# A change to a kernel

A Trainium2 kernel in Tile. Each change is traced through the code before it is run; then its result is given, and at the end why.

## The kernel

This version passes the check below. Lines that stand in the diff are not repeated here, as marked.

~~~python
# ... lines 1 to 4 stand in the diff
from concourse import mybir
# ... lines 6 to 18 stand in the diff
    tc: tile.TileContext,
    x: bass.AP,
# ... lines 21 to 27 stand in the diff
    nc = tc.nc
    B, L, D = x.shape
    NF = ffn_w.shape[0]
    C = D // P
# ... lines 32 to 313 stand in the diff
    import concourse.bacc as bacc
    from concourse.bass_utils import run_bass_kernel_spmd
    given = {k.removeprefix("L0_cond_"): np.asarray(a) for k, a in inputs.items()}
    x = given["x"]
    D = x.shape[2]
# ... lines 319 to 336 stand in the diff
        ),
    }
    arrays = {f"in_{k}": np.ascontiguousarray(a) for k, a in arrays.items()}
    nc = bacc.Bacc("TRN2", target_bir_lowering=False, num_devices=1)
    args = [
        nc.dram_tensor(k, a.shape, mybir.dt.from_np(a.dtype), kind="ExternalInput").ap() for k, a in arrays.items()
    ]
    args.append(nc.dram_tensor("out", x.shape, F32, kind="ExternalOutput").ap())
    with tile.TileContext(nc) as tc:
        tile_cond_transformer_block(tc, *args)
    return run_bass_kernel_spmd(nc, [arrays], core_ids=[0]).results[0]["out"]
~~~

## The check

Each version is built for the chip and then run in the instruction-level simulator with its race detector on. The run must end, and the outputs must be finite and agree with the reference within bounds. A version can fail by a data race, a semaphore race, a deadlock, NaN or inf, wrong values, a read of memory that it has not written, or a refusal by the build. The simulator fills memory that was never written with NaN and refuses most reads of bytes that still belong to an earlier tile. Tile gives a tile its slot at its first write; tiles of one tag take their slots in the order in which the code first writes them, while other ready work may be reordered; a deadlock over slots is found when the kernel is built.

## Change 1, to the kernel above

~~~diff
--- before.py
+++ after.py
@@ -1,4 +1,5 @@
 import math
+from collections import deque
 from contextlib import ExitStack
 import concourse.bass as bass
 import concourse.tile as tile
@@ -6,13 +7,19 @@
 from concourse.masks import make_identity
 from concourse._compat import with_exitstack
 F32 = mybir.dt.float32
+F32R = mybir.dt.float32r
+I32 = mybir.dt.int32
 AF = mybir.ActivationFunctionType
 ALU = mybir.AluOpType
 AX = mybir.AxisListType
 PSUM = bass.MemoryType.PSUM
+DRAM = bass.MemoryType.DRAM
 P = 128
 EPS = 1e-6
 N_HEADS = 16
+NB = 512
+def raw(ap):
+    return ap.bitcast(F32)
 @with_exitstack
 def tile_cond_transformer_block(
     ctx: ExitStack,
@@ -21,7 +28,8 @@
     cond_t: bass.AP,
     mod_w: bass.AP,
     mod_b: bass.AP,
-    attn_w: bass.AP,
+    qk_w: bass.AP,
+    vo_w: bass.AP,
     ffn_w: bass.AP,
     out: bass.AP,
 ):
@@ -32,282 +40,476 @@
     DH = D // N_HEADS
     HG = P // DH
     T = L // P
+    NH = L // NB
+    TB = NB // P
     NT = B * T
-    NB = 512
-    NH = L // NB
     SCALE = 1.0 / math.sqrt(DH)
+    KROWS = 3 * DH
     const = ctx.enter_context(tc.tile_pool(name="const", bufs=1))
-    xpool = ctx.enter_context(tc.tile_pool(name="xpool", bufs=1))
+    dram = ctx.enter_context(tc.tile_pool(name="dram", bufs=1, space=DRAM))
     ident = const.tile([P, P], F32, tag="ident", name="ident")
     make_identity(nc, ident)
-    eps = const.tile([P, 1], F32, tag="eps", name="eps")
-    nc.vector.memset(eps, EPS)
-    ssq = const.tile([P, 2, NT], F32, tag="ssq", name="ssq")
-    inv = const.tile([P, 2, NT], F32, tag="inv", name="inv")
+    ones = const.tile([P, DH], F32, tag="ones", name="ones")
+    nc.vector.memset(ones, 1.0)
     mod = const.tile([P, 4 * C, B], F32, tag="mod", name="mod")
-    xs = [xpool.tile([P, D], F32, tag=f"x{t}", name=f"x{t}") for t in range(NT)]
+    def dram_tile(shape, name: str):
+        return dram.tile(shape, F32, tag=name, name=name)
+    x1_d = [dram_tile([P, D], f"x1d{t}") for t in range(NT)]
+    ffn_d = [dram_tile([P, 2, 3 * D], f"ffnd{f}") for f in range(NF)]
     def x_rows(ap: bass.AP, t: int):
         return ap[t // T, (t % T) * P : (t % T + 1) * P, :]
-    def square_sum(norm: int, t: int, scratch):
-        nc.scalar.activation(scratch, xs[t], AF.Square, accum_out=ssq[:, norm, t : t + 1])
-    def inverse_rms(norm: int, b: int):
-        cols = inv[:, norm, b * T : (b + 1) * T]
-        nc.scalar.activation(cols, ssq[:, norm, b * T : (b + 1) * T], AF.Sqrt, bias=eps, scale=1.0 / D)
-        nc.vector.reciprocal(cols, cols)
-    def normed(norm: int, t: int, sb, ps, dst, col: int):
+    def split(hi, lo, src, eng=None):
+        nc.scalar.copy(hi, src)
+        (eng or nc.vector).tensor_tensor(lo, src, raw(hi), ALU.subtract)
+    def inverse_rms(sb, ssq, name: str):
+        n = ssq.shape[1]
+        v, r, w = (sb.tile([P, n], F32, tag=f"rs{k}", name=f"{name}_{k}", bufs=2) for k in range(3))
+        nc.vector.tensor_scalar(v, ssq, 1.0 / D, EPS, ALU.mult, ALU.add)
+        half = w.bitcast(I32)
+        nc.vector.tensor_scalar(half, v.bitcast(I32), 1, None, ALU.logical_shift_right)
+        nc.vector.tensor_scalar(r.bitcast(I32), half, -1.0, float(0x5F3759DF), ALU.mult, ALU.add)
+        for _ in range(4):
+            nc.vector.tensor_tensor(w, r, r, ALU.mult)
+            nc.vector.tensor_tensor(w, w, v, ALU.mult)
+            nc.vector.tensor_scalar(w, w, -0.5, 1.5, ALU.mult, ALU.add)
+            nc.vector.tensor_tensor(r, r, w, ALU.mult)
+        return r
+    def normed(sb, ps, norm: int, t: int, xt, inv, yh, yl, col: int):
         b = t // T
         xn = sb.tile([P, D], F32, tag="xn", name=f"xn{norm}_{t}", bufs=2)
-        nc.vector.tensor_scalar_mul(xn, xs[t], inv[:, norm, t : t + 1])
+        nc.vector.tensor_scalar_mul(xn, xt, inv)
         pt = ps.tile([P, NB], F32, tag="w", name=f"pn{norm}_{t}")
         for c in range(C):
             nc.tensor.transpose(pt[:, c * P : (c + 1) * P], xn[:, c * P : (c + 1) * P], ident)
+        y = sb.tile([P, C, P], F32, tag="y32", name=f"y{norm}_{t}", bufs=2)
         for c in range(C):
             nc.vector.tensor_scalar(
-                dst[:, c, col : col + P],
+                y[:, c, :],
                 pt[:, c * P : (c + 1) * P],
                 mod[:, 2 * norm * C + c, b : b + 1],
                 mod[:, (2 * norm + 1) * C + c, b : b + 1],
                 ALU.mult,
                 ALU.add,
             )
+        split(yh[:, :, col : col + P], yl[:, :, col : col + P], y)
+    def three(out_ap, wh, wl, mh, ml, first: bool, last: bool):
+        nc.tensor.matmul(out_ap, wl, mh, start=first, stop=False)
+        nc.tensor.matmul(out_ap, wh, ml, start=False, stop=False)
+        nc.tensor.matmul(out_ap, wh, mh, start=False, stop=last)
     with ExitStack() as phase:
-        wpool = phase.enter_context(tc.tile_pool(name="wpool", bufs=1))
         sb = phase.enter_context(tc.tile_pool(name="sb", bufs=2))
-        ps = phase.enter_context(tc.tile_pool(name="ps", bufs=3, space=PSUM))
-        ps_sc = phase.enter_context(tc.tile_pool(name="ps_sc", bufs=2, space=PSUM))
+        ps = phase.enter_context(tc.tile_pool(name="ps", bufs=2, space=PSUM))
+        ps_st = phase.enter_context(tc.tile_pool(name="ps_st", bufs=3, space=PSUM))
+        ps_s = phase.enter_context(tc.tile_pool(name="ps_s", bufs=2, space=PSUM))
         ps_av = phase.enter_context(tc.tile_pool(name="ps_av", bufs=1, space=PSUM))
-        wq, wk, wv, wo = (wpool.tile([P, C, D], F32, tag=f"w{i}", name=f"w{i}") for i in range(4))
-        condT = const.tile([P, B], F32, tag="condT", name="condT")
-        modw = sb.tile([P, 4 * D], F32, tag="v", name="modw", bufs=1)
-        modb = const.tile([P, 4 * C], F32, tag="modb", name="modb")
+        kst = [sb.tile([P, HG, L], F32R, tag=f"kst{i}", name=f"kst{i}", bufs=1) for i in range(2)]
+        for k in kst:
+            nc.gpsimd.memset(raw(k[KROWS : KROWS + 1]), 1.0)
+        qk_d, o_d, v_d = {}, {}, {}
+        for b in range(B):
+            for h in range(NH):
+                o_d[b, h] = dram_tile([P, C, 2, NB], f"od{b}_{h}")
+                for hg in range(C):
+                    for which in range(2):
+                        qk_d[b, hg, which, h] = dram_tile([2, DH, HG, NB], f"qkd{b}_{hg}_{which}_{h}")
+            v_d[b] = dram_tile([P, T, D], f"vd{b}")
+        wqk_d = {(i, hg): dram_tile([P, 2 * D], f"wqkd{i}_{hg}") for i in range(2) for hg in range(C)}
+        wvo_d = {i: dram_tile([P, 2, C * D], f"wvod{i}") for i in range(2)}
+        condT = sb.tile([P, B], F32, tag="condT", name="condT", bufs=1)
+        modw = sb.tile([P, 4 * D], F32, tag="wvo", name="modw", bufs=1)
+        modb = sb.tile([P, 4 * C], F32, tag="modb", name="modb", bufs=1)
         nc.scalar.dma_start(out=condT, in_=cond_t)
         nc.scalar.dma_start(out=modb, in_=mod_b)
         nc.scalar.dma_start(out=modw, in_=mod_w)
-        for t in range(T):
-            nc.sync.dma_start(out=xs[t], in_=x_rows(x, t))
-        for i, w in ((2, wv), (0, wq), (1, wk), (3, wo)):
-            nc.scalar.dma_start(out=w, in_=attn_w[i])
-        for t in range(T, NT):
-            nc.sync.dma_start(out=xs[t], in_=x_rows(x, t))
         pm = ps.tile([P, 4 * C, B], F32, tag="w", name="pm")
         for j in range(4 * C):
             nc.tensor.matmul(pm[:, j, :], modw[:, j * P : (j + 1) * P], condT, start=True, stop=True)
         nc.vector.tensor_tensor(mod, pm, modb.unsqueeze(2).to_broadcast([P, 4 * C, B]), ALU.add)
-        yT, v, qk, oT = {}, {}, {}, {}
-        def norm1_stat(b: int, t: int):
-            scratch = sb.tile([P, D], F32, tag="xn", name=f"sq1_{b}_{t}", bufs=2)
-            square_sum(0, b * T + t, scratch)
-        def norm1_tile(b: int, t: int):
-            if t == 0:
-                yT[b] = sb.tile([P, C, L], F32, tag="yT", name=f"yT{b}", bufs=1)
-            normed(0, b * T + t, sb, ps, yT[b], t * P)
-        def project_qk(b: int, hg: int, which: int, half: int):
-            if (which, half) == (0, 0):
-                qk[b, hg] = sb.tile([P, 2, L], F32, tag="qk", name=f"qk{b}_{hg}", bufs=2)
-            w = (wq, wk)[which]
-            pp = ps.tile([P, NB], F32, tag="w", name=f"pqk{b}_{hg}_{which}_{half}")
-            for c in range(C):
+        made = set()
+        def weights_qk(i: int, hg: int, name: str):
+            wt = sb.tile([P, 2, C, P], F32R, tag="wqk", name=f"wqk{name}", bufs=3)
+            flat = wt.rearrange("p s c m -> p (s c m)")
+            if (i, hg) in made:
+                nc.sync.dma_start(out=raw(flat), in_=wqk_d[i, hg])
+            else:
+                made.add((i, hg))
+                st = sb.tile([P, D], F32, tag="stage", name=f"st{name}", bufs=2)
+                nc.sync.dma_start(out=st, in_=qk_w[i, hg])
+                split(flat[:, :D], flat[:, D:], st)
+                nc.sync.dma_start(out=wqk_d[i, hg], in_=raw(flat))
+            return wt
+        def weights_vo(i: int, name: str):
+            wt = sb.tile([P, 2, C, D], F32R, tag="wvo", name=f"wvo{name}", bufs=1)
+            flat = wt.rearrange("p s c m -> p s (c m)")
+            if i in made:
+                nc.sync.dma_start(out=raw(flat), in_=wvo_d[i])
+            else:
+                made.add(i)
+                for c in range(C):
+                    st = sb.tile([P, D], F32, tag="stage", name=f"st{name}_{c}", bufs=2)
+                    nc.sync.dma_start(out=st, in_=vo_w[i, c])
+                    split(wt[:, 0, c], wt[:, 1, c], st)
+                nc.sync.dma_start(out=wvo_d[i], in_=raw(flat))
+            return wt
+        yT = {}
+        def norm_block(b: int, h: int):
+            xt, inv = {}, {}
+            def stat():
+                ssq = sb.tile([P, TB], F32, tag="ssq", name=f"ssq1_{b}_{h}")
+                for i in range(TB):
+                    t = b * T + h * TB + i
+                    xt[i] = sb.tile([P, D], F32, tag="xt", name=f"xt{t}", bufs=TB)
+                    nc.sync.dma_start(out=xt[i], in_=x_rows(x, t))
+                    scr = sb.tile([P, D], F32, tag="xn", name=f"sq1_{t}", bufs=2)
+                    nc.scalar.activation(scr, xt[i], AF.Square, accum_out=ssq[:, i : i + 1])
+                inv[0] = inverse_rms(sb, ssq, f"ir1_{b}_{h}")
+            def one(i: int):
+                if i == 0:
+                    yT[b, h] = sb.tile([P, 2, C, NB], F32R, tag="yT", name=f"yT{b}_{h}", bufs=2)
+                y = yT[b, h]
+                normed(sb, ps, 0, b * T + h * TB + i, xt[i], inv[0][:, i : i + 1], y[:, 0], y[:, 1], i * P)
+            return [stat] + [lambda i=i: one(i) for i in range(TB)]
+        def project_qk(b: int, hg: int, which: int, h: int, shared):
+            got = {}
+            def half(k: int):
+                if k == 0:
+                    if which not in shared:
+                        shared[which] = weights_qk(which, hg, f"{b}_{hg}_{which}_{h}")
+                    got["pp"] = ps.tile([P, NB], F32, tag="w", name=f"pqk{b}_{hg}_{which}_{h}")
+                pp, wt, y = got["pp"], shared[which], yT[b, h]
+                for c in (2 * k, 2 * k + 1):
+                    three(pp, wt[:, 0, c], wt[:, 1, c], y[:, 0, c], y[:, 1, c], c == 0, c == C - 1)
+                if k == 1:
+                    e = sb.tile([P, 2, NB], F32R, tag="qke", name=f"qke{b}_{hg}_{which}_{h}")
+                    scale = 1.0 if which else SCALE
+                    nc.scalar.mul(e[:, 0], pp, scale)
+                    nc.vector.scalar_tensor_tensor(e[:, 1], pp, scale, raw(e[:, 0]), ALU.mult, ALU.subtract)
+                    for j in range(HG):
+                        nc.sync.dma_start(
+                            out=qk_d[b, hg, which, h][:, :, j, :].rearrange("s p n -> p s n"),
+                            in_=raw(e[j * DH : (j + 1) * DH]),
+                        )
+            return [lambda: half(0), lambda: half(1)]
+        def project_v(b: int, t: int, shared):
+            got = {}
+            def half(k: int):
+                if k == 0:
+                    if "v" not in shared:
+                        shared["v"] = weights_vo(0, f"v{b}_{t}")
+                    got["pp"] = ps.tile([P, NB], F32, tag="w", name=f"pv{b}_{t}")
+                pp, wt, y = got["pp"], shared["v"], yT[b, t // TB]
+                cols = slice(t % TB * P, (t % TB + 1) * P)
+                for c in (2 * k, 2 * k + 1):
+                    three(pp, y[:, 0, c, cols], y[:, 1, c, cols], wt[:, 0, c], wt[:, 1, c], c == 0, c == C - 1)
+                if k == 1:
+                    ve = sb.tile([P, D], F32, tag="ve", name=f"ve{b}_{t}", bufs=1)
+                    nc.scalar.copy(ve, pp)
+                    nc.sync.dma_start(out=v_d[b][:, t, :], in_=ve)
+            return [lambda: half(0), lambda: half(1)]
+        def project_out(b: int, t: int, shared):
+            got = {}
+            def half(k: int):
+                if k == 0:
+                    if "o" not in shared:
+                        shared["o"] = weights_vo(1, f"o{b}_{t}")
+                    got["o"] = sb.tile([P, C, 2, P], F32R, tag="ot", name=f"ot{b}_{t}")
+                    cols = slice(t % TB * P, (t % TB + 1) * P)
+                    nc.sync.dma_start(
+                        out=raw(got["o"]).rearrange("p c s n -> p (c s) n"),
+                        in_=o_d[b, t // TB][:, :, :, cols].rearrange("p c s n -> p (c s) n"),
+                    )
+                    got["x"] = sb.tile([P, D], F32, tag="xo", name=f"xo{b}_{t}")
+                    nc.sync.dma_start(out=got["x"], in_=x_rows(x, b * T + t))
+                    got["pp"] = ps.tile([P, NB], F32, tag="w", name=f"po{b}_{t}")
+                pp, wt, o = got["pp"], shared["o"], got["o"]
+                for c in (2 * k, 2 * k + 1):
+                    three(pp, o[:, c, 0], o[:, c, 1], wt[:, 0, c], wt[:, 1, c], c == 0, c == C - 1)
+                if k == 1:
+                    nc.vector.tensor_tensor(got["x"], pp, got["x"], ALU.add)
+                    nc.sync.dma_start(out=x1_d[b * T + t], in_=got["x"])
+            return [lambda: half(0), lambda: half(1)]
+        def split_ffn(f: int, a: int):
+            st = sb.tile([P, D], F32, tag="stage", name=f"fst{f}_{a}", bufs=2)
+            nc.sync.dma_start(out=st, in_=ffn_w[f, :, a * D : (a + 1) * D])
+            e = sb.tile([P, 2, D], F32R, tag="fse", name=f"fse{f}_{a}", bufs=1)
+            split(e[:, 0], e[:, 1], st)
+            nc.sync.dma_start(out=ffn_d[f][:, :, a * D : (a + 1) * D], in_=raw(e))
+        units = [(b, hg, h) for b in range(B) for hg in range(C) for h in range(NH)]
+        NU = len(units)
+        qst, vt = {}, {}
+        def load_k(b: int, hg: int):
+            k = kst[(b * C + hg) % 2]
+            for h in range(NH):
+                cols = slice(h * NB, (h + 1) * NB)
+                src = qk_d[b, hg, 1, h].rearrange("s p j n -> (s p) j n")
+                nc.sync.dma_start(out=raw(k[0:DH, :, cols]), in_=src[0:DH])
+                nc.sync.dma_start(out=raw(k[DH:KROWS, :, cols]), in_=src)
+        def load_v(b: int, hg: int):
+            vt[b, hg] = sb.tile([P, T, P], F32, tag="vt", name=f"vt{b}_{hg}")
+            nc.sync.dma_start(out=vt[b, hg], in_=v_d[b][:, :, hg * P : (hg + 1) * P])
+        def load_q(u: int):
+            b, hg, h = units[u]
+            q = sb.tile([P, HG, NB], F32R, tag="qst", name=f"qst{u}", bufs=2)
+            src = qk_d[b, hg, 0, h].rearrange("s p j n -> (s p) j n")
+            nc.sync.dma_start(out=raw(q[0 : 2 * DH]), in_=src)
+            nc.sync.dma_start(out=raw(q[2 * DH : KROWS]), in_=src[0:DH])
+            qst[u] = q
+        nmax = {}
+        def max_pass(u: int, n: int):
+            b, hg, _ = units[u]
+            if n == 0:
+                nmax[u] = sb.tile([P, 2, HG * TB], F32, tag="nmax", name=f"nmax{u}")
+            half, j, qt = n % NH, n // NH // TB, n // NH % TB
+            s = ps_s.tile([P, NB], F32, tag="s", name=f"s{u}_{n}")
+            nc.tensor.matmul(
+                s,
+                qst[u][0:KROWS, j, qt * P : (qt + 1) * P],
+                kst[(b * C + hg) % 2][0:KROWS, j, half * NB : (half + 1) * NB],
+                start=True,
+                stop=True,
+            )
+            nc.vector.tensor_reduce(nmax[u][:, half, n // NH : n // NH + 1], s, AX.X, ALU.max, negate=True)
+        NM = HG * TB * NH
+        def max_rows(u: int):
+            nm = sb.tile([P, HG * TB], F32, tag="nm", name=f"nm{u}")
+            nc.vector.tensor_tensor(nm, nmax[u][:, 0], nmax[u][:, 1], ALU.min)
+            pm = ps.tile([P, P], F32, tag="w", name=f"pm{u}")
+            nc.tensor.transpose(pm[0 : HG * TB], nm, ident)
+            row = sb.tile([HG * TB, P], F32R, tag="row", name=f"row{u}")
+            nc.scalar.copy(row, pm[0 : HG * TB])
+            nc.sync.dma_start(
+                out=raw(qst[u][KROWS : KROWS + 1]).rearrange("o j (i n) -> (o j i) n", n=P), in_=raw(row)
+            )
+        probs, accs, avs = {}, {}, {}
+        def weights(u: int, k: int, j: int):
+            b, hg, _ = units[u]
+            if j == 0:
+                probs[u, k] = sb.tile([P, HG, NB], F32, tag="prob", name=f"prob{u}_{k}", bufs=3)
+            st = ps_st.tile([P, NB], F32, tag="st", name=f"st{u}_{k}_{j}")
+            nc.tensor.matmul(
+                st,
+                kst[(b * C + hg) % 2][0 : KROWS + 1, j, k * P : (k + 1) * P],
+                qst[u][0 : KROWS + 1, j, :],
+                start=True,
+                stop=True,
+            )
+            nc.scalar.activation(probs[u, k][:, j], st, AF.Exp)
+        def weighted(u: int, k: int):
+            b, hg, h = units[u]
+            if k == 0:
+                avs[u] = ps_av.tile([P, NB], F32, tag="av", name=f"av{u}")
+            for j in range(HG):
                 nc.tensor.matmul(
-                    pp,
-                    w[:, c, hg * P : (hg + 1) * P],
-                    yT[b][:, c, half * NB : (half + 1) * NB],
-                    start=(c == 0),
-                    stop=(c == C - 1),
+                    avs[u][j * DH : (j + 1) * DH],
+                    vt[b, hg][:, k, j * DH : (j + 1) * DH],
+                    probs[u, k][:, j],
+                    start=(k == 0),
+                    stop=(k == T - 1),
                 )
-            dst = qk[b, hg][:, which, half * NB : (half + 1) * NB]
-            if which == 0:
-                nc.vector.tensor_scalar_mul(dst, pp, SCALE)
-            else:
-                nc.scalar.copy(dst, pp)
-        def project_v(b: int):
-            v[b] = sb.tile([P, T, D], F32, tag="v", name=f"v{b}", bufs=1)
-            for t in range(T):
-                pp = ps.tile([P, NB], F32, tag="w", name=f"pv{b}_{t}")
-                for c in range(C):
-                    nc.tensor.matmul(
-                        pp, yT[b][:, c, t * P : (t + 1) * P], wv[:, c, :], start=(c == 0), stop=(c == C - 1)
-                    )
-                if t % 2:
-                    nc.scalar.copy(v[b][:, t, :], pp)
-                else:
-                    nc.vector.tensor_copy(v[b][:, t, :], pp)
-        def project_out(b: int, t: int):
-            pp = ps.tile([P, NB], F32, tag="w", name=f"po{b}_{t}")
-            for c in range(C):
-                nc.tensor.matmul(
-                    pp, oT[b, c][:, t * P : (t + 1) * P], wo[:, c, :], start=(c == 0), stop=(c == C - 1)
+            if k == 1:
+                accs[u] = sb.tile([P, HG, NB], F32, tag="acc", name=f"acc{u}", bufs=1)
+                nc.gpsimd.tensor_tensor(accs[u], probs[u, 0], probs[u, 1], ALU.add)
+            elif k > 1:
+                nc.gpsimd.tensor_tensor(accs[u], accs[u], probs[u, k], ALU.add)
+            if k == T - 1:
+                a = sb.tile([P, NB], F32, tag="avs", name=f"avs{u}", bufs=1)
+                nc.scalar.copy(a, avs[u])
+                avs[u] = a
+        def normalize(u: int):
+            b, hg, h = units[u]
+            pp = ps.tile([P, NB], F32, tag="w", name=f"psum{u}")
+            for j in range(HG):
+                nc.tensor.matmul(pp[j * DH : (j + 1) * DH], ones, accs[u][:, j], start=True, stop=True)
+            sums = sb.tile([P, NB], F32, tag="sums", name=f"sums{u}", bufs=1)
+            nc.scalar.copy(sums, pp)
+            few = sb.tile([P, NB // DH], F32, tag="few", name=f"few{u}")
+            for j in range(HG):
+                nc.sync.dma_start(
+                    out=few[j * DH : (j + 1) * DH],
+                    in_=sums[j * DH : j * DH + 1].rearrange("o (p f) -> (o p) f", p=DH),
                 )
-            xt = xs[b * T + t]
-            nc.vector.tensor_tensor(xt, pp, xt, ALU.add)
-            scratch = sb.tile([P, D], F32, tag="xn", name=f"sq2_{b}_{t}", bufs=2)
-            square_sum(1, b * T + t, scratch)
-        live = {}
-        def scores(b: int, hg: int, qt: int, pair: int):
-            if pair == 0:
-                sums = sb.tile([P, HG], F32, tag="sums", name=f"sums{b}_{hg}_{qt}", bufs=3)
-                live[b, hg, qt] = (sums, {}, {})
-            sums, probs, _ = live[b, hg, qt]
-            heads = (2 * pair, 2 * pair + 1)
-            sc = {j: ps_sc.tile([P, L], F32, tag="sc", name=f"sc{b}_{hg}_{qt}_{j}") for j in heads}
-            for half in range(NH):
-                for j in heads:
-                    rows = slice(j * DH, (j + 1) * DH)
-                    nc.tensor.matmul(
-                        sc[j][:, half * NB : (half + 1) * NB],
-                        qk[b, hg][rows, 0, qt * P : (qt + 1) * P],
-                        qk[b, hg][rows, 1, half * NB : (half + 1) * NB],
-                        start=True,
-                        stop=True,
-                    )
-            for j in heads:
-                nmax = sb.tile([P, 1], F32, tag="nmax", name=f"nmax{b}_{hg}_{qt}_{j}", bufs=4)
-                nc.vector.tensor_reduce(nmax, sc[j], AX.X, ALU.max, negate=True)
-                probs[j] = sb.tile([P, L], F32, tag="prob", name=f"prob{b}_{hg}_{qt}_{j}", bufs=4)
-                nc.scalar.activation(probs[j], sc[j], AF.Exp, bias=nmax, accum_out=sums[:, j : j + 1])
-        def transposes(b: int, hg: int, qt: int, pair: int):
-            _, probs, probsT = live[b, hg, qt]
-            for j in (2 * pair, 2 * pair + 1):
-                probsT[j] = sb.tile([P, L], F32, tag="probT", name=f"probT{b}_{hg}_{qt}_{j}", bufs=6)
-                for half in range(NH):
-                    pt = ps.tile([P, NB], F32, tag="w", name=f"pt{b}_{hg}_{qt}_{j}_{half}")
-                    for k in range(NB // P):
-                        col = half * NB + k * P
-                        nc.tensor.transpose(pt[:, k * P : (k + 1) * P], probs[j][:, col : col + P], ident)
-                    dst = probsT[j][:, half * NB : (half + 1) * NB]
-                    if half:
-                        nc.scalar.copy(dst, pt)
-                    else:
-                        nc.vector.tensor_copy(dst, pt)
-        def weighted_sum(b: int, hg: int, qt: int):
-            sums, _, probsT = live.pop((b, hg, qt))
-            rec = sb.tile([P, HG], F32, tag="rec", name=f"rec{b}_{hg}_{qt}")
-            nc.vector.reciprocal(rec, sums)
-            recb = sb.tile([P, HG, DH], F32, tag="recb", name=f"recb{b}_{hg}_{qt}")
-            nc.vector.tensor_copy(recb, rec.unsqueeze(2).to_broadcast([P, HG, DH]))
-            av = ps_av.tile([P, P], F32, tag="av", name=f"av{b}_{hg}_{qt}")
+            nc.vector.reciprocal(few, few)
+            rd = dram_tile([P, NB // DH], f"rd{u}")
+            nc.sync.dma_start(out=rd, in_=few)
+            recb = sb.tile([P, NB], F32, tag="recb", name=f"recb{u}", bufs=1)
+            for j in range(HG):
+                nc.sync.dma_start(
+                    out=recb[j * DH : (j + 1) * DH],
+                    in_=rd[j * DH : (j + 1) * DH].rearrange("(o p) f -> o (p f)", o=1).to_broadcast([DH, NB]),
+                )
+            o = avs[u]
+            nc.vector.tensor_tensor(o, o, recb, ALU.mult)
+            e = sb.tile([P, 2, NB], F32R, tag="oe", name=f"oe{u}", bufs=1)
+            split(e[:, 0], e[:, 1], o)
+            nc.sync.dma_start(out=o_d[b, h][:, hg], in_=raw(e))
+        queue = deque()
+        def enqueue(pieces):
+            queue.extend(pieces)
+        def queue_qk(b: int, hgs, hs):
+            for hg in hgs:
+                shared = {}
+                for which in (1, 0):
+                    for h in hs:
+                        enqueue(project_qk(b, hg, which, h, shared))
+        def queue_batch(b: int):
+            for h in range(NH):
+                enqueue(norm_block(b, h))
+                shared = {}
+                queue_qk(b, range(C), [h])
+                for i in range(TB):
+                    enqueue(project_v(b, h * TB + i, shared))
+        def drain():
+            while queue:
+                queue.popleft()()
+        for h in range(NH):
+            enqueue(norm_block(0, h))
+        queue_qk(0, [0], range(NH))
+        shared = {}
+        for t in range(T):
+            enqueue(project_v(0, t, shared))
+        drain()
+        queue_qk(0, range(1, C), range(NH))
+        queue_batch(1)
+        def max_steps(u: int):
+            for n in range(NM):
+                yield n
+        load_k(0, 0)
+        load_v(0, 0)
+        load_q(0)
+        for n in range(NM):
+            max_pass(0, n)
+        max_rows(0)
+        load_q(1)
+        late = deque()
+        chunks = deque((f, a) for f in range(NF) for a in range(3))
+        shared_o = {}
+        for u, (b, hg, h) in enumerate(units):
+            if (hg, h) == (0, 0) and 0 < b < B - 1:
+                queue_batch(b + 1)
             for k in range(T):
+                todo = NM // T if u + 1 < NU else 0
                 for j in range(HG):
-                    head = hg * HG + j
-                    nc.tensor.matmul(
-                        av[j * DH : (j + 1) * DH, :],
-                        v[b][:, k, head * DH : (head + 1) * DH],
-                        probsT[j][:, k * P : (k + 1) * P],
-                        start=(k == 0),
-                        stop=(k == T - 1),
-                    )
-            pr = ps.tile([P, P], F32, tag="w", name=f"pr{b}_{hg}_{qt}")
-            nc.tensor.transpose(pr, recb.rearrange("p h d -> p (h d)"), ident)
-            recT = sb.tile([P, P], F32, tag="recT", name=f"recT{b}_{hg}_{qt}")
-            nc.scalar.copy(recT, pr)
-            if qt == 0:
-                oT[b, hg] = sb.tile([P, L], F32, tag=f"oT{hg}", name=f"oT{b}_{hg}", bufs=1)
-            nc.vector.tensor_tensor(oT[b, hg][:, qt * P : (qt + 1) * P], av, recT, ALU.mult)
-        def ahead(b: int, hg: int, n: int):
-            if hg == C - 2 and b + 1 < B and n % 2:
-                norm1_stat(b + 1, n // 2)
-            if hg < C - 1:
-                if n % 4 == 2:
-                    project_qk(b, hg + 1, n // 8, n // 4 % 2)
-            elif b + 1 < B:
-                if n == 0:
-                    inverse_rms(0, b + 1)
-                if n < T:
-                    norm1_tile(b + 1, n)
-                elif n % 2:
-                    project_qk(b + 1, 0, (n - T) // 4, (n - T) // 2 % 2)
-        def finish(b: int, hg: int, qt: int, pair: int):
-            transposes(b, hg, qt, pair)
-            if pair == 0:
-                return
-            weighted_sum(b, hg, qt)
-            if hg == C - 1:
-                project_out(b, qt)
-                if qt == T - 1:
-                    inverse_rms(1, b)
-                    if b + 1 < B:
-                        project_v(b + 1)
-        for t in range(T):
-            norm1_stat(0, t)
-        inverse_rms(0, 0)
-        for t in range(T):
-            norm1_tile(0, t)
-        project_v(0)
-        for which in range(2):
-            for half in range(NH):
-                project_qk(0, 0, which, half)
-        before = None
-        for b in range(B):
-            for hg in range(C):
-                for n in range(2 * T):
-                    step = (b, hg, n // 2, n % 2)
-                    scores(*step)
-                    ahead(b, hg, n)
-                    if before is not None:
-                        finish(*before)
-                    before = step
-        finish(*before)
+                    weights(u, k, j)
+                    for n in range(k * todo + j * todo // HG, k * todo + (j + 1) * todo // HG):
+                        max_pass(u + 1, n)
+                    if j == 1:
+                        if k:
+                            weighted(u, k - 1)
+                        elif u:
+                            weighted(u - 1, T - 1)
+                            normalize(u - 1)
+                            pb, phg, ph = units[u - 1]
+                            if phg == C - 1:
+                                for i in range(TB):
+                                    late.append(project_out(pb, ph * TB + i, shared_o))
+                if k == 0:
+                    if h == 0 and (b * C + hg + 1) < B * C:
+                        nxt = b * C + hg + 1
+                        load_k(nxt // C, nxt % C)
+                        load_v(nxt // C, nxt % C)
+                if k == T - 1 and u + 2 < NU:
+                    max_rows(u + 1)
+                    load_q(u + 2)
+                elif k == T - 1 and u + 1 < NU:
+                    max_rows(u + 1)
+                steps_left = (C - hg) * NH * T - (h * T + k)
+                rate = -(-len(queue) // steps_left) if queue else 0
+                for _ in range(rate):
+                    queue.popleft()()
+                if not queue and late:
+                    for _ in range(1):
+                        if not queue and late:
+                            enqueue(late.popleft())
+                        queue.popleft()()
+                if b > 0 and chunks and k % 2 == 0:
+                    split_ffn(*chunks.popleft())
+            if h == NH - 1 and hg == C - 1:
+                drain()
+        weighted(NU - 1, T - 1)
+        normalize(NU - 1)
+        for i in range(TB):
+            late.append(project_out(B - 1, (NH - 1) * TB + i, shared_o))
+        while late:
+            enqueue(late.popleft())
+        drain()
+        while chunks:
+            split_ffn(*chunks.popleft())
     with ExitStack() as phase:
         fpool = phase.enter_context(tc.tile_pool(name="fpool", bufs=1))
         sb = phase.enter_context(tc.tile_pool(name="sb2", bufs=2))
         ps = phase.enter_context(tc.tile_pool(name="ps2", bufs=4, space=PSUM))
         ps_acc = phase.enter_context(tc.tile_pool(name="ps_acc", bufs=1, space=PSUM))
-        fw = []
-        for f in range(NF):
-            w = fpool.tile([P, 3, D], F32, tag=f"f{f}", name=f"f{f}")
-            nc.sync.dma_start(out=w.rearrange("p a d -> p (a d)"), in_=ffn_w[f])
-            fw.append(w)
-        TB = NB // P
-        y2T, twice = {}, {}
+        fh = {}
+        def load_lo(n: int, f: int):
+            if n == 0:
+                fh[f] = fpool.tile([P, 3, D], F32R, tag=f"fh{f}", name=f"fh{f}")
+                nc.sync.dma_start(out=raw(fh[f]).rearrange("p a d -> p (a d)"), in_=ffn_d[f][:, 0])
+            lo = sb.tile([P, 3, D], F32R, tag="fl", name=f"fl{n}_{f}", bufs=3)
+            nc.sync.dma_start(out=raw(lo).rearrange("p a d -> p (a d)"), in_=ffn_d[f][:, 1])
+            return lo
+        y2T, twice, x1t, inv2 = {}, {}, {}, {}
+        def norm2_stat(n: int):
+            ssq = sb.tile([P, TB], F32, tag="ssq", name=f"ssq2_{n}")
+            for i in range(TB):
+                t = n * TB + i
+                x1t[t] = sb.tile([P, D], F32, tag="x1", name=f"x1_{t}", bufs=TB)
+                nc.sync.dma_start(out=x1t[t], in_=x1_d[t])
+                xr = sb.tile([P, D], F32, tag="xr", name=f"xr{t}", bufs=2 * TB)
+                nc.sync.dma_start(out=xr, in_=x_rows(x, t))
+                scr = sb.tile([P, D], F32, tag="xn", name=f"sq2_{t}", bufs=2)
+                nc.scalar.activation(scr, x1t[t], AF.Square, accum_out=ssq[:, i : i + 1])
+                nc.gpsimd.tensor_tensor(xr, xr, x1t[t], ALU.add)
+                twice[t] = xr
+            inv2[n] = inverse_rms(sb, ssq, f"ir2_{n}")
         def norm2_tile(n: int, i: int):
             t = n * TB + i
             if i == 0:
-                y2T[n] = sb.tile([P, C, NB], F32, tag="y2T", name=f"y2T{n}")
-            normed(1, t, sb, ps, y2T[n], i * P)
-            xr = sb.tile([P, D], F32, tag="xr", name=f"xr{t}", bufs=TB + 1)
-            nc.scalar.dma_start(out=xr, in_=x_rows(x, t))
-            nc.gpsimd.tensor_tensor(xr, xr, xs[t], ALU.add)
-            twice[t] = xr
+                y2T[n] = sb.tile([P, 2, C, NB], F32R, tag="y2T", name=f"y2T{n}")
+            y = y2T[n]
+            normed(sb, ps, 1, t, x1t.pop(t), inv2[n][:, i : i + 1], y[:, 0], y[:, 1], i * P)
         def hidden(n: int, f: int):
+            lo = load_lo(n, f)
             parts = []
+            y = y2T[n]
             for a in range(2):
                 pp = ps.tile([P, NB], F32, tag="w", name=f"ph{n}_{f}_{a}")
                 for c in range(C):
-                    nc.tensor.matmul(
-                        pp,
-                        fw[f][:, a, c * P : (c + 1) * P],
-                        y2T[n][:, c, :],
-                        start=(c == 0),
-                        stop=(c == C - 1),
-                    )
+                    cols = slice(c * P, (c + 1) * P)
+                    three(pp, fh[f][:, a, cols], lo[:, a, cols], y[:, 0, c], y[:, 1, c], c == 0, c == C - 1)
                 parts.append(pp)
             gate, hid = parts
             h = sb.tile([P, NB], F32, tag="h", name=f"h{n}_{f}")
             nc.scalar.activation(h, gate, AF.Sigmoid)
             nc.vector.tensor_tensor(h, gate, h, ALU.mult)
             nc.vector.tensor_tensor(h, hid, h, ALU.mult)
-            return h
-        def accumulate(n: int, f: int, h, acc):
+            e = sb.tile([P, 2, NB], F32R, tag="he", name=f"he{n}_{f}")
+            split(e[:, 0], e[:, 1], h, nc.gpsimd)
+            return e, lo
+        def accumulate(n: int, f: int, e, lo, acc):
             for i in range(TB):
-                nc.tensor.matmul(
-                    acc[i], h[:, i * P : (i + 1) * P], fw[f][:, 2, :], start=(f == 0), stop=(f == NF - 1)
-                )
+                cols = slice(i * P, (i + 1) * P)
+                three(acc[i], e[:, 0, cols], e[:, 1, cols], fh[f][:, 2], lo[:, 2], f == 0, f == NF - 1)
                 if f == NF - 1:
                     t = n * TB + i
                     res = twice.pop(t)
                     nc.vector.tensor_tensor(res, acc[i], res, ALU.add)
                     nc.sync.dma_start(out=x_rows(out, t), in_=res)
+        norm2_stat(0)
         for i in range(TB):
             norm2_tile(0, i)
         before = None
         for n in range(NT // TB):
             acc = [ps_acc.tile([P, D], F32, tag=f"acc{i}", name=f"acc{n}_{i}") for i in range(TB)]
             for f in range(NF):
-                h = hidden(n, f)
+                e, lo = hidden(n, f)
                 if before is not None:
                     accumulate(*before)
-                before = (n, f, h, acc)
-                if (n + 1) * TB < NT and f % 3 == 2 and f // 3 < TB:
-                    norm2_tile(n + 1, f // 3)
+                before = (n, f, e, lo, acc)
+                if (n + 1) * TB < NT:
+                    if f == 1:
+                        norm2_stat(n + 1)
+                    if f % 3 == 2 and f // 3 < TB:
+                        norm2_tile(n + 1, f // 3)
         accumulate(*before)
 def kernel(**inputs):
     import numpy as np
@@ -319,18 +521,19 @@
     C = D // P
     NF = given["gate_w"].shape[0] // P
     norms = ("g1", "b1", "g2", "b2")
-    def blocks(w):
-        return w.reshape(NF, P, C, P).transpose(0, 3, 2, 1).reshape(NF, P, D)
+    def blocks(w, n):
+        return w.reshape(n, P, C, P).transpose(0, 3, 2, 1).reshape(n, P, D)
     arrays = {
         "x": x,
         "cond_t": given["cond_256"].T,
         "mod_w": np.concatenate([given[f"{n}w"].T for n in norms], axis=1),
         "mod_b": np.concatenate([given[f"{n}b"].reshape(C, P) for n in norms], axis=0).T,
-        "attn_w": np.stack([given[w].reshape(D, C, P).transpose(2, 1, 0) for w in ("Wq", "Wk", "Wv", "Wo")]),
+        "qk_w": np.stack([blocks(given[w], C) for w in ("Wq", "Wk")]),
+        "vo_w": np.stack([given[w].T.reshape(C, P, D) for w in ("Wv", "Wo")]),
         "ffn_w": np.concatenate(
             [
-                blocks(given["gate_w"]),
-                blocks(given["hid_w"]),
+                blocks(given["gate_w"], NF),
+                blocks(given["hid_w"], NF),
                 given["out_w"].reshape(D, NF, P).transpose(1, 2, 0),
             ],
             axis=2,
~~~

### Trace

**Step 1, the hunks in order.**
- Header: `deque`, `F32R`, `I32`, `DRAM`, `NB = 512` and `raw`, a bitcast to F32.
- Signature: `attn_w` becomes `qk_w` and `vo_w`.
- Setup: `KROWS = 3 * DH`, a DRAM pool, and tiles `x1_d` and `ffn_d`. The resident `xs` tiles go.
- Helpers: `split`, `inverse_rms` by integer shift and four Newton steps, `normed` through `y32`, and `three`.
- Phase 1 pools: PSUM `ps` 2, `ps_st` 3, `ps_s` 2, `ps_av` 1. SBUF holds `kst`. DRAM tiles are `qk_d`, `o_d`, `v_d`, `wqk_d` and `wvo_d`.
- Projections become closures in `queue`. Attention becomes `max_pass`, `max_rows`, `weights`, `weighted` and `normalize`.
- Driver: initial drain, loads, unit loop, and `late` and `chunks`.
- Phase 2: the FFN uses hi/lo weights from `ffn_d` and x1 from `x1_d`.
- Host: new packing of the weights.

**Step 2, sizes.** `pt` [P, NB] takes `C * P` columns and `three` is called for c in `(2 * k, 2 * k + 1)` with k in 0, 1. These fit C = 4, so D = 512, DH = 32 and HG = 4. The old code's `sc` [P, L] halves and `NB // P` suggest L = 1024, hence T = 8, NH = 2, TB = 4. B is not printed, and `queue_batch(1)` needs B of at least 2.

**Step 3, PSUM.** Each phase 1 tile is at most 2 KiB per partition, and 2 + 3 + 2 + 1 = 8 banks. Phase 2 uses 4 for `w` and four `acc{i}`, again 8. Both fit exactly.

**Step 4, SBUF of phase 1, bytes per partition.** kst 32768, wvo 16384, wqk 12288, stage 4096, yT 32768, xt 8192, xn 4096, y32 4096, qke 8192, ve 2048, ot 8192, xo 4096, fse 4096, vt 8192, qst 16384, prob 24576, acc 8192, avs, sums and recb 6144, oe 4096, row 1024. The sum is 209920. Small tiles, for a B near 4: ident 512, ones 128, mod 256, condT 32, modb 64, ssq 64, rs 192, nmax 256, nm 128, few 128, which is 1760. The total of 211680 is under about 208 KiB. It is tight but fits, with B the only open term.

**Step 5, score arithmetic.** `load_q` puts hi, lo in rows 0..63 and hi in rows 64..95. `load_k` puts hi in rows 0..31 and hi, lo in rows 32..95. The products are hi·hi, lo·hi and hi·lo, as wanted. Row 96 of `kst` is 1.0 from the memset and row 96 of `qst` is the negated maximum from `max_rows`. Does a K load clobber row 96? Its destinations end at `KROWS`, so no.

**Step 6, maximum bookkeeping.** NM = 4·4·2 = 32 and todo = 4. For k = 0 the calls are n = 0..3; for k = 3, 12..15; for k = 7, 28..31. All 32 precede `max_rows(u + 1)`. Column `n // NH` is j·4 + qt, which matches `(o j i)` in the row write.

**Step 7, slots of `qst`.** Two buffers; `load_q(u + 2)` is written after the last `weights(u, 7, 3)`, so the slot of u can be released by then. Closed by the position of `load_q(u + 2)` under `k == T - 1`.

**Step 8, who writes `qk_d` before each load?** The prologue enqueues both norm blocks, `queue_qk(0, [0], range(NH))` and the eight `project_v`, then calls `drain()`. At this point the written tiles are qk_d[0, 0, 0..1, 0..1] and `v_d[0]`. Next comes `queue_qk(0, range(1, C), range(NH))`, which only appends closures: 3·2·2·2 = 24 pieces. `queue_batch(1)` appends 2·(5 + 16 + 8) = 58. Nothing drains after that. `load_k(0, 0)`, `load_q(0)` and `load_q(1)` read hg = 0 only and are covered.

**Step 9, first trip of the unit loop.** u = 0, (b, hg, h) = (0, 0, 0), k = 0. After the j loop, `if k == 0:` and `if h == 0 and (b * C + hg + 1) < B * C:` are both true. nxt = 1, so `load_k(0, 1)` runs. It reads `qk_d[b, hg, 1, h]` for hg = 1, h = 0 and 1. Could any pop have come first? The pops stand at `for _ in range(rate): queue.popleft()()`, below this block in the same trip. The j loop calls `weights` and `max_pass` only, as u = 0 skips `weighted`. So no DMA into qk_d[0, 1, 1, 0] or qk_d[0, 1, 1, 1] has been issued when the load is written. `half(1)` for the first of them is the second piece popped, later in this trip; the other is the fourth, at k = 1.

**Step 10, can ordering repair it?** Tile derives dependencies from the order in which accesses are written. The read comes first, so the later projection's store is at most a write-after-read. It cannot supply the read. The load takes unwritten DRAM bytes into `kst[1]`, and no later `load_k(0, 1)` replaces them before units 2 and 3 use that buffer.

**Step 11, later loads.** Rate is ceil(82/64) = 2 at first and falls to 1 after 18 steps. At step 16, `load_k(0, 2)` follows 32 pops, covering the 16 pieces of hg 1 and 2. At step 48, `load_k(1, 0)` follows 66 pops; batch 1 has had 42 pieces, and its h = 1 K projection ends at piece 29 + 5 + 2 = 36. `load_q(2)` at the end of u = 0 follows 14 pops and needs 6. Only the first load is early.

**Step 12, remaining places.** `accs` has one buffer: `weighted(u, 1)` is called at k = 2, after `normalize(u - 1)` at k = 0, which closes it. Phase 2 reads `ffn_d` only after `while chunks` has emptied. `x1_d` is written by the final `late` drain. The single-partition rearrangements in `max_rows` and `normalize` depend on the builder's handling of the merged leading axis; the printed lines do not settle it.

**Step 13, weighing.** The read in Step 9 is certain on every schedule. Build refusals over F32R operands or tight space are only possible. If the unwritten bytes were allowed through, they would be NaN in the scores, but the read itself is met first. The forecast is a read of never-written memory: the DRAM tiles qk_d[0, 1, 1, *] in the first trip.

Verdict before the run: it reads memory that it has not written, or goes out of bounds (chance of passing: 4 in 100).

### Result

The version deadlocked.

~~~text
DeadlockException: Deadlock detected!
Tile wvov2_0_5121 (needed by I-5122, InstDMACopy from kernel.py::145) is waiting for a slot of tag 'wvo' of pool 'sb' (bufs=1); all of that tag's slots are held by wvoo0_0_3967.
Tile qst13_5617 (needed by I-5618, InstDMACopy from kernel.py::254) is waiting for a slot of tag 'qst' of pool 'sb' (bufs=2); all of that tag's slots are held by qst11_4819, qst12_5212.
Tile vt1_3_5696 (needed by I-5697, InstDMACopy from kernel.py::249) is waiting for a slot of tag 'vt' of pool 'sb' (bufs=2); all of that tag's slots are held by vt1_1_4066, vt1_2_4893.
Tile wqk2_1_0_1_6095 (needed by I-6096, InstDMACopy from kernel.py::133) is waiting for a slot of tag 'wqk' of pool 'sb' (bufs=3); all of that tag's slots are held by wqk2_0_0_1_5881, wqk2_0_1_1_5793, wqk2_1_1_1_5969.
Tile ot0_3_7024 (needed by I-7025, InstDMACopy from kernel.py::217) is waiting for a slot of tag 'ot' of pool 'sb' (bufs=2); all of that tag's slots are held by ot0_1_6919, ot0_2_6969.
Tile xo0_3_7026 (needed by I-7027, InstDMACopy from kernel.py::222) is waiting for a slot of tag 'xo' of pool 'sb' (bufs=2); all of that tag's slots are held by xo0_1_6921, xo0_2_6971.
Tile xn0_22_5698 (needed by I-5699, InstTensorScalarPtr from kernel.py::80) is waiting for a slot of tag 'xn' of pool 'sb' (bufs=2); all of that tag's slots are held by xn0_20_5560, xn0_21_5620.
Tile xt26_7334 (needed by I-7335, InstDMACopy from kernel.py::162) is waiting for a slot of tag 'xt' of pool 'sb' (bufs=4); all of that tag's slots are held by xt22_5499, xt23_5503, xt24_7326, xt25_7330.
If the tiles on a line above must be live at the same time, raise bufs= for their tag or give some of them another tag.
  line 548, in kernel: with tile.TileContext(nc) as tc:
~~~

## Trying a fix

By the first line, `wvov2_0` needs the one `wvo` slot, held by `wvoo0_0`. `project_out(0, 0)` loads that tile at the last step of u = 7. The change's one `shared_o` keeps it for every later `project_out`, so uses written after `queue_batch(2)`'s V projection hold the slot. The other lines likely follow from it. Clearing `shared_o` beside `queue_batch(b + 1)`, after `drain()`, ends that life without a second 16384-byte buffer; a new dict would miss closures already in `late`.

Two early reads also stand there. Step 9 found `load_k(0, 1)`. `load_v(1, 0)` at step 48 follows 42 of batch 1's 58 pieces, yet V ends at 58. K moves to the end of the h = 0 unit, V into its own group's first step.

~~~diff
--- before.py
+++ after.py
@@ -386,4 +386,5 @@
         for u, (b, hg, h) in enumerate(units):
             if (hg, h) == (0, 0) and 0 < b < B - 1:
+                shared_o.clear()
                 queue_batch(b + 1)
             for k in range(T):
@@ -403,9 +404,10 @@
                                 for i in range(TB):
                                     late.append(project_out(pb, ph * TB + i, shared_o))
-                if k == 0:
-                    if h == 0 and (b * C + hg + 1) < B * C:
+                if h == 0:
+                    if k == 0 and u:
+                        load_v(b, hg)
+                    if k == T - 1 and (b * C + hg + 1) < B * C:
                         nxt = b * C + hg + 1
                         load_k(nxt // C, nxt % C)
-                        load_v(nxt // C, nxt % C)
                 if k == T - 1 and u + 2 < NU:
                     max_rows(u + 1)
~~~

The last use of each `wvo` tile now precedes the next tile's first write. `load_k(0, 1)` follows 14 pops and needs 4; `load_v` follows the batch's drain and precedes `weighted(u, 0)` at k = 1. No tile grows, so space is unchanged at 211680 of about 212,800 by Step 4. What remains is a refusal or wrong address from the single-partition rearrangements, or an F32R rule that the deadlock hid. A pass is likelier than not. Chance of passing: 66 in 100.

The patched version was refused by the build.

~~~text
ValueError: I-787: neuron-cc cannot compile the DMA traced at kernel.py:280. Its destination access pattern on qst0_681 is [[128, 16], [1, 128]] ([step, count] in elements, after Bass reshaped it to match the other side), starting at element 196608. Dim 0 has a step of 128, but dim 0 on SB visits partitions, which are 2048 elements apart in this tensor. To stay inside one partition, make that partition dim 0 with a count of 1 and put the steps in later dims, for example tile[p : p + 1, :].rearrange("o (a b) -> o a b", b=...). To visit several partitions, step a multiple of 2048 elements, or issue one DMA for each step of dim 0.
  line 552, in kernel: return run_bass_kernel_spmd(nc, [arrays], core_ids=[0]).results[0]["out"]
~~~

### A second try, on top of the first

The deadlock is gone and the run now reaches a build refusal that it hid; Step 12 left this layout open. The message names the destination on `qst0`: 16 steps of 128 in dim 0, starting at element 196608 = 96 * 2048, so the row `KROWS`. The change's `(o j i) n` makes 16 segments of one partition pose as 16 partitions, while dim 0 must step 2048. The source `row` really has 16 partitions and the destination only one, yet both sides were written with one shape. A DRAM tile between them gives each DMA its own: 16 rows out, one row of 2048 back. `normalize` makes the same slip in its source: `(o p) f` splits one `sums` row of 512 over 32 would-be partitions. It gets a DRAM tile as well.

~~~diff
--- before.py
+++ after.py
@@ -278,6 +278,9 @@
             row = sb.tile([HG * TB, P], F32R, tag="row", name=f"row{u}")
             nc.scalar.copy(row, pm[0 : HG * TB])
+            rm = dram_tile([HG * TB, P], f"rm{u}")
+            nc.sync.dma_start(out=rm, in_=raw(row))
             nc.sync.dma_start(
-                out=raw(qst[u][KROWS : KROWS + 1]).rearrange("o j (i n) -> (o j i) n", n=P), in_=raw(row)
+                out=raw(qst[u][KROWS : KROWS + 1]).rearrange("o j n -> o (j n)"),
+                in_=rm[0 : HG * TB].rearrange("(o p) n -> o (p n)", o=1),
             )
         probs, accs, avs = {}, {}, {}
@@ -324,8 +327,10 @@
             nc.scalar.copy(sums, pp)
             few = sb.tile([P, NB // DH], F32, tag="few", name=f"few{u}")
+            sd = dram_tile([HG, NB], f"sd{u}")
             for j in range(HG):
+                nc.sync.dma_start(out=sd[j : j + 1], in_=sums[j * DH : j * DH + 1])
                 nc.sync.dma_start(
                     out=few[j * DH : (j + 1) * DH],
-                    in_=sums[j * DH : j * DH + 1].rearrange("o (p f) -> (o p) f", p=DH),
+                    in_=sd[j : j + 1].rearrange("o (p f) -> (o p) f", p=DH),
                 )
             nc.vector.reciprocal(few, few)
~~~

Each SBUF side now takes its partitions from dim 0: `row` 16, row `KROWS` of `qst` 1, each `sums` row 1, `few` 32 at a time. Element order is kept, 16 * 128 = 2048 and 32 * 16 = 512, and the written order gives Tile each DRAM write before its read. The new tiles take no SBUF. Left open are another layout refusal, F32R rules and numerical bounds, none yet reached by a run; these weigh less than the closed faults. Chance of passing: 72 in 100.

The patched version passed the check.

The first try's run shows the deadlock gone under the slot cure and the moved loads together, neither tested alone. The second try changed only the DRAM layouts, and the refusal went; the patched version was not run on a chip. "Two early reads" undercounts: `load_v(2, 0)` and `load_v(3, 0)` were early too, each after 48 of 58 pieces, and the same move mends them. The patch cures. It gives up the earlier K and V prefetch and adds DRAM hops to `max_rows` and `normalize`.

## Why change 1 failed

With one slot, a tile must have no use written after its successor's first write if that use waits behind the successor. This follows from Tile's release after all accessors and its order of first writes within a tag. Here `project_out(0, 1)` writes a `pp` of tag `w`, whose first write comes after that of `project_v(2, 0)`. That one needs the new `wvo` tile, which closes the cycle. Before the change the four weights had tags of their own in `wpool`, so nothing recycled.

The second fault rests on the Trainium skill's SBUF page and on the message: an SBUF operand takes its partitions from dim 0 alone, and the page on DMA gives the same rule for DMAs. One partition's row cannot be walked as several. The old code took `nmax` as a bias and turned `recb` with a transpose, so it had no such DMA.

The trace in hindsight. No step followed tag `wvo`. Step 4 counted its 16384 bytes, and Step 7 tested slot lifetime for `qst` only. `bufs=1` beside `if "o" not in shared:` and a loop-wide `shared_o = {}` showed a handle outliving `queue_batch(b + 1)`. It was assumed that a tag which fits also recycles.

Steps 8 to 10 found another real fault, apart from the deadlock and the refused layout: `load_k(0, 1)` is emitted before its projections. Step 13 wrongly ranked it first, since a build deadlock leaves no program to run.

Step 11's "Only the first load is early" is false. At step 48 `load_v(1, 0)` comes before `project_v(1, 4)`, which starts only at piece 51, so token tiles 4 to 7 of `v_d[1]` are wholly unwritten. The same holds for batches 2 and 3.

Step 12 left the single-partition rearrangements to the builder. The dim 0 rule decides them from the printed lines: `(o j i)` and `(o p)` both make partitions out of steps inside one.

The patched version has none of these faults. That the early reads would fail was never shown by a run, since the deadlock came first and the first try had already moved them.

To carry over. When a change caches a tile handle across deferred work, list for its tag every later first write up to the handle's last use; with `bufs=1`, any such write by another user before that last use can deadlock the build, and does so when the last use is itself held behind the waiting tile. Rank such a build deadlock ahead of any fault that needs a run.
